# A change to a kernel

A Trainium2 kernel in raw Bass. Each change is traced through the code before it is run; then its result is given, and at the end why.

## The inputs

The reference program's inputs, by name, type and shape:

~~~text
x: float32 [12500, 16]
src: int32 [412500]
dst: int32 [412500]
edge_attr_13: float32 [412500, 13]
edge_type_8: int32 [412500]
edge_weight: float32 [412500]
L1_gnn_W1: float32 [8, 16, 16]
L1_gnn_root1: float32 [16, 16]
L1_gnn_b1: float32 [16]
L1_gnn_W2: float32 [8, 16, 16]
L1_gnn_root2: float32 [16, 16]
L1_gnn_b2: float32 [16]
L2_gnn_fnet_w1: float32 [13, 32]
L2_gnn_fnet_b1: float32 [32]
L2_gnn_fnet_w2: float32 [32, 256]
L2_gnn_fnet_b2: float32 [256]
L2_gnn_gru_w_ih: float32 [48, 16]
L2_gnn_gru_w_hh: float32 [48, 16]
L2_gnn_gru_b_ih: float32 [48]
L2_gnn_gru_b_hh: float32 [48]
~~~

## The kernel

This version passes the check below. Parts that the changes do not touch are left out, as marked.

~~~python
from contextlib import ExitStack
import concourse.bass as bass
from concourse import mybir
F32 = mybir.dt.float32
I32 = mybir.dt.int32
BF16 = mybir.dt.bfloat16
ALU = mybir.AluOpType
ACT = mybir.ActivationFunctionType
AX = mybir.AxisListType
P = 128
N, E = 12500, 412500
F = 16
R = 8
FD, HID = 13, 32
NJ = -(-N // P)
NPAD = NJ * P
C = 52
CHUNKS = 62
PAIRS = CHUNKS // 2
T = C * CHUNKS
EP = T * P
assert EP >= E and EP - E < 4 * P and NPAD > N
# ... lines 23 to 26 left out
TILES = C // Q
# ... lines 28 to 30 left out
SETS = C // SET
assert SETS % 2 == 0
BATCHES = [range(a, min(a + 4, TILES)) for a in range(0, TILES, 4)]
GATHERS = 16 * C
EPS = 1e-5
# ... lines 36 to 47 stand in the diff
        self.settle()
def loop_pairs(eng, body, steps=None, end=PAIRS):
    n0 = steps.n if steps else 0
    body(0, True)
    if steps:
        steps.per = steps.n - n0
    with eng.Fori(1, end) as t:
# ... lines 55 to 58 left out
        if steps:
            assert steps.n - n1 == steps.per
            steps.t = None
            steps.n += (end - 2) * steps.per
def gnn_kernel(nc, x, src, dst, edge_attr, edge_type, edge_weight, W1, root1, b1, W2, root2, b2,
               fw1, fb1, fw2, fb2, w_ih, w_hh, b_ih, b_hh, out):
    ctx = ExitStack()
    with ctx:
        ctx.enter_context(nc.allow_non_contiguous_dma(reason="small weights turned while they load"))
        def sb(name, shape, dt=F32):
            return ctx.enter_context(nc.sbuf_tensor(name, shape, dt))
        def ps(name, width):
# ... lines 71 to 78 stand in the diff
        xi_rows = dram("xi_rows", (EP, F))
        seg_rows = dram("seg_rows", (EP, F))
        type_rows = dram("type_rows", (EP, R))
        spread_rows = dram("spread_rows", (EP + NPAD, NE))
# ... lines 83 to 88 stand in the diff
        ROOT = sb("ROOT", [P, NJ * F])
        CNT, END, START = sb("CNT", [P, NJ]), sb("END", [P, NJ], I32), sb("START", [P, NJ], I32)
        FULL, OUTDEG, NA, NB = (sb(n, [P, NJ]) for n in ("FULL", "OUTDEG", "NA", "NB"))
        big = sb("big", [P, BIG])
        GB = [sb(f"GB{h}", [P, C * 2 * F]) for h in range(2)]
        OS = [sb(f"OS{h}", [P, C * NE]) for h in range(2)]
        IN = [sb(f"IN{h}", [P, C * F]) for h in range(2)]
        ROWS = [sb(f"ROWS{h}", [P, C * ACC]) for h in range(2)]
        IDX = [sb(f"IDX{h}", [P, C], I32) for h in range(2)]
        EDST = [sb(f"EDST{h}", [P, C], I32) for h in range(2)]
        ETYP = [sb(f"ETYP{h}", [P, C], I32) for h in range(2)]
        EWT = [sb(f"EWT{h}", [P, C]) for h in range(2)]
        KEY, DUP, KT = (sb(n, [P, C]) for n in ("KEY", "DUP", "KT"))
        LOI, HII = sb("LOI", [P, C], I32), sb("HII", [P, C], I32)
        LOB, HIB = sb("LOB", [P, C], BF16), sb("HIB", [P, C], BF16)
        TH = sb("TH", [P, C * R])
# ... lines 105 to 114 stand in the diff
        CONT_T, A_T, B_T, CARRY_T = (sb(n, [F, P]) for n in ("CONT_T", "A_T", "B_T", "CARRY_T"))
        LAST, CARRY = sb("LAST", [P, F]), sb("CARRY", [P, F])
        BD = {name: sb(f"BD_{name}", [G * F, G * w]) for name, w in
              (("rel", R * F), ("root", F), ("b2", F), ("ih", 3 * F), ("hh", 3 * F))}
        HT = sb("HT", [G * F, P])
        B1, B2 = sb("B1", [P, F]), sb("B2", [P, F])
        BIH, BHH = sb("BIH", [P, 3 * F]), sb("BHH", [P, 3 * F])
        FW1 = sb("FW1", [Q * FD, Q * HID])
        FB1 = sb("FB1", [P, 1])
        FW2IO, FW2 = sb("FW2IO", [P, F * F]), sb("FW2", [P, Q * F * F])
        AT, HIDT = sb("AT", [Q * FD, 4 * P]), sb("HIDT", [P, 4 * P])
        psW = [ps(f"psW{i}", 2 * 512) for i in range(2)]
        psM = ps("psM", 2 * 512)
        psT, psH = ps("psT", 512), ps("psH", 512)
        dst_all = big[:, 0:T].bitcast(I32)
        typ_all = big[:, T:2 * T].bitcast(I32)
        hot_w = HALF * P // 2
        hoth_w = HALF * NJ // 2
        hot_lo = [big[:, i * hot_w:(i + 1) * hot_w].bitcast(BF16).rearrange("p (c k) -> p c k", c=HALF) for i in range(2)]
# ... lines 134 to 139 stand in the diff
        den = GB[0]
        acc_in = [big[:, r * NJ * ACC:(r + 1) * NJ * ACC] for r in range(4)]
        acc_sum = big[:, 4 * NJ * ACC:5 * NJ * ACC]
        node_ext = big[:, 0:NJ * NE].rearrange("p (j k) -> p j k", j=NJ)
        type_cnt = big[:, NJ * NE:NJ * (NE + R)]
        stage = [big[:, i * G * R * F:(i + 1) * G * R * F] for i in range(2)]
        pair_tab = big[:, 0:NJ * 2 * F].rearrange("p (j k) -> p j k", j=NJ)
        prod = [big[:, i * Q * F * F:(i + 1) * Q * F * F] for i in range(3)]
        m_edge = big[:, 3 * Q * F * F:3 * Q * F * F + C * F].rearrange("p (c k) -> p c k", c=C)
        GI = big[:, 0:NJ * 3 * F].rearrange("p (j k) -> p j k", j=NJ)
        GH = big[:, NJ * 3 * F:2 * NJ * 3 * F].rearrange("p (j k) -> p j k", j=NJ)
# ... lines 151 to 154 left out
        def spread(col, n, w):
            return col.unsqueeze(2).to_broadcast([P, n, w])
        def over(row, n, w):
            return row.unsqueeze(1).to_broadcast([P, n, w])
        PASSES = ["xi", "conv1", "conv2", "edge1", "edge2", "sum3"]
        idx_ready = {q: sem(f"{q}_idx_ready") for q in PASSES}
        gathered = {q: [sem(f"{q}_gathered{h}") for h in range(2)] for q in PASSES}
# ... lines 162 to 167 stand in the diff
        accs_cleared, spread_cleared = sem("accs_cleared"), [sem(f"spread_cleared{h}") for h in range(2)]
        prepared = sem("prepared")
        dve_step = sem("dve_step")
        to_act, from_act = sem("to_act"), sem("from_act")
        table_ready, table_stored = sem("table_ready"), sem("table_stored")
        hist_in = [sem(f"hist_in{h}") for h in range(2)]
        hist_read = sem("hist_read")
        hot_ready, hot_used = sem("hot_ready"), sem("hot_used")
        types_stored = [sem(f"types_stored{h}") for h in range(2)]
        hist_done, hist_copied, hist_stored, count_in = sem("hist_done"), sem("hist_copied"), sem("hist_stored"), sem("count_in")
        totals_ready, offsets_ready = sem("totals_ready"), sem("offsets_ready")
        cont_ready, cont_turned = sem("cont_ready"), sem("cont_turned")
        last_ready, last_turned, carry_ready, carry_turned, carry_out = (
            sem(n) for n in ("last_ready", "last_turned", "carry_ready", "carry_turned", "carry_out"))
        carry_added, ends_in = sem("carry_added"), sem("ends_in")
        starts_out, first_in = sem("starts_out"), sem("first_in")
        msg_in = [sem(f"msg_in{h}") for h in range(2)]
        msg_read, msg_scanned = sem("msg_read"), sem("msg_scanned")
        key_ready, key_spread, eq_done, msg_ready, key_used = (
            sem(n) for n in ("key_ready", "key_spread", "eq_done", "msg_ready", "key_used"))
        merged, rows_ready, scat_idx_ready = sem("merged"), sem("rows_ready"), sem("scat_idx_ready")
        scattered = [sem(f"scattered{i}") for i in range(2)]
        acc_loaded, acc_used = [sem(f"acc_loaded{i}") for i in range(4)], sem("acc_used")
        lin_in, lin_turned, lin_copied, lin_mult, lin_out = (
            sem(n) for n in ("lin_in", "lin_turned", "lin_copied", "lin_mult", "lin_out"))
        rel_stored = [sem(f"rel_stored{i}") for i in range(2)]
        attr_in = [sem(f"attr_in{h}") for h in range(2)]
        attr_turned, attr_copied, hid_done, hid_relu, w_ready, w_used, m_reduced = (
            sem(n) for n in ("attr_turned", "attr_copied", "hid_done", "hid_relu", "w_ready", "w_used", "m_reduced"))
        out_ready, out_stored = sem("out_ready"), sem("out_stored")
# ... lines 198 to 200 left out
        fw2_ready, first_placed = sem("fw2_ready"), sem("first_placed")
        def hold(eng, name, s, value):
            eng.wait_ge(s, value)
            eng.sem_inc(held[name], 1)
        block = ctx.enter_context(nc.Block())
        @block.sync
# ... lines 207 to 218 stand in the diff
            def put(o, i, s=weights_in):
                sp.dma_start(o, i).then_inc(s, 16)
            def conv_weights(W, root, bias, B, s):
                for j in range(G):
                    rows = slice(j * F, (j + 1) * F)
                    put(BD["rel"][rows, j * R * F:(j + 1) * R * F].rearrange("i (r o) -> i r o", r=R),
                        W.rearrange("r i o -> i r o"), s)
                    put(BD["root"][rows, j * F:(j + 1) * F], root, s)
                if bias is not None:
                    put(B[:, :], bias.unsqueeze(0).to_broadcast([P, F]), s)
            conv_weights(W1, root1, b1, B1, weights_in)
            put(B2[:, :], b2.unsqueeze(0).to_broadcast([P, F]))
            put(BIH[:, :], b_ih.unsqueeze(0).to_broadcast([P, 3 * F]))
            put(BHH[:, :], b_hh.unsqueeze(0).to_broadcast([P, 3 * F]))
            for j in range(G):
                rows = slice(j * F, (j + 1) * F)
                put(BD["b2"][rows, j * F:(j + 1) * F], fb2.rearrange("(i o) -> i o", i=F))
                put(BD["ih"][rows, j * 3 * F:(j + 1) * 3 * F], w_ih.rearrange("o i -> i o"))
                put(BD["hh"][rows, j * 3 * F:(j + 1) * 3 * F], w_hh.rearrange("o i -> i o"))
            for q in range(Q):
                put(FW1[q * FD:(q + 1) * FD, q * HID:(q + 1) * HID], fw1)
                put(FB1[q * HID:(q + 1) * HID, :], fb1.unsqueeze(1))
                put(FW2IO[q * HID:(q + 1) * HID, :], fw2)
# ... lines 242 to 257 stand in the diff
                    hold(sp, "sp", scanned["xi"], k + 1)
# ... lines 259 to 266 stand in the diff
            for h in range(2):
                sp.wait_ge(stored["xi"][h], 16 * PAIRS)
                sp.wait_ge(types_stored[h], 16 * PAIRS)
            sp.wait_ge(hist_copied, 1)
            sp.dma_start(count_row, HIDT[0:NJ, 0:P]).then_inc(hist_stored, 16)
            sp.wait_ge(hist_stored, 16)
            sp.dma_start(CNT[:, :], count_row.rearrange("a b -> (a b)").rearrange("(p j) -> p j", p=P)).then_inc(count_in, 16)
            store_table(2, node_rows, big[:, 0:NJ * NE])
            def msg_pair(t, first):
                for h in range(2):
                    k = t * 2 + h
                    if not first:
# ... lines 279 to 286 stand in the diff
                sp.wait_ge(scattered[i], 8 * C * CHUNKS)
            for r in range(2 * SET):
                if r >= 4:
                    sp.wait_ge(acc_used, r - 3)
                sp.dma_start(acc_in[r % 4], accs[r][0:NPAD, :].rearrange("(p j) d -> p (j d)", p=P)).then_inc(acc_loaded[r % 4], 16)
# ... lines 292 to 296 left out
            def store_pass(name):
                def pair(t, first):
                    for h in range(2):
                        hold(sp, "sp", scanned[name], t * 2 + h + 1)
                        sp.dma_start(edge_cols(seg_rows, t * 2 + h, 1), OS[h][:, 0:C * F]).then_inc(stored[name][h], 16)
                return pair
            store_rel(LIN_OF["conv1"])
            loop_pairs(sp, store_pass("conv1"))
            sp.wait_ge(lin_mult, 2 * GROUPS)
            conv_weights(W2, root2, None, None, conv2_weights_in)
            store_rel(LIN_OF["conv2"])
# ... lines 308 to 314 stand in the diff
                        load(t * 2 + h + 2, h, t)
                        hold(sp, "sp", scanned[name], t * 2 + h + 1)
                        sp.dma_start(edge_cols(seg_rows, t * 2 + h, 1), OS[h][:, 0:C * F]).then_inc(stored[name][h], 16)
                for h in range(2):
                    load(h, h, 0)
                loop_pairs(sp, pair, end=PAIRS - 1)
                for h in range(2):
                    sp.wait_ge(scanned[name], CHUNKS - 1 + h)
                    sp.dma_start(edge_cols(seg_rows, CHUNKS - 2 + h, 1), OS[h][:, 0:C * F]).then_inc(stored[name][h], 16)
            store_table(3, pair_rows, big[:, 0:NJ * 2 * F])
            edge_pass("edge1", 0)
            store_table(4, pair_rows, big[:, 0:NJ * 2 * F])
# ... lines 327 to 331 left out
            sp.dma_start(out[0:full * NJ, :].rearrange("(p j) f -> p (j f)", p=full), X[0:full, :]).then_inc(out_stored, 16)
            sp.dma_start(out[full * NJ:N, :].rearrange("(a j) f -> a (j f)", a=1),
                         X[full:full + 1, 0:(N - full * NJ) * F]).then_inc(out_stored, 16)
            sp.wait_ge(out_stored, 32)
        @block.gpsimd
        def _(pool):
            nc.gpsimd.memset(EDGES[:, 0:1], -2).then_inc(held["pool"], 1)
            nc.gpsimd.memset(EDGES[:, 1:2], -1).then_inc(held["pool"], 1)
# ... lines 340 to 342 left out
            pool.sem_inc(iota_done, 1)
            def gather(rows, w, slot, c, idx):
                return nc.gpsimd.indirect_dma_start(
                    out=slot[:, c * w:(c + 1) * w], out_offset=None, in_=rows[:, :],
                    in_offset=bass.IndirectOffsetOnAxis(ap=idx, axis=0))
            def scatter(rows, w, slot, c, idx, op=ALU.bypass):
                return nc.gpsimd.indirect_dma_start(
                    out=rows[:, :], out_offset=bass.IndirectOffsetOnAxis(ap=idx, axis=0),
                    in_=slot[:, c * w:(c + 1) * w], in_offset=None, compute_op=op)
            def gather_pass(name, rows, w, freed):
                def pair(t, first):
                    for h in range(2):
                        k = t * 2 + h
                        hold(pool, "pool", idx_ready[name], k + 1)
                        if not first:
                            if freed is None:
# ... lines 359 to 361 left out
                        for c in range(C):
                            gather(rows, w, GB[h], c, IDX[h][:, c:c + 1]).then_inc(gathered[name][h], 16)
                return pair
            carries = [0]
            def finish_segments(name, rows, w, dest):
                carries[0] += 1
                n = carries[0]
                pool.wait_ge(carry_out, n)
                for h in range(2):
                    pool.wait_ge(types_stored[h] if name == "types" else stored[name][h], 16 * PAIRS)
                scatter(rows, w, CARRY, 0, FIRSTROW[:, 0:1], ALU.add).then_inc(carry_added, 16)
# ... lines 373 to 378 stand in the diff
            for h in range(2):
                pool.wait_ge(spread_cleared[h], 16 * PAIRS)
            pool.wait_ge(table_stored, 32)
            gather(node_rows, NE, FIRST, 0, DST0[:, 0:1]).then_inc(first_in, 16)
            for j in range(NJ):
                scatter(spread_rows, NE, big, j, START[:, j:j + 1]).then_inc(starts_out, 16)
            def scatter_pair(t, first):
                for h in range(2):
                    hold(pool, "pool", rows_ready, t * 2 + h + 1)
                    hold(pool, "pool", scat_idx_ready, t * 2 + h + 1)
                    for g in range(SETS):
# ... lines 390 to 392 left out
                        for q in range(SET):
                            c = g * SET + q
                            scatter(accs[(g % 2) * SET + q], ACC, ROWS[h], c, IDX[h][:, c:c + 1], ALU.add)\
# ... lines 396 to 411 left out
        def _(act):
            asked = [0]
            lins = [0]
            def function(o, i, f, **kw):
                asked[0] += 1
                act.wait_ge(to_act, asked[0])
                nc.scalar.activation(o, i, f, **kw).then_inc(from_act, 1)
            def index_pass(name, table):
                def pair(t, first):
                    for h in range(2):
                        if not first:
                            hold(act, "act", gathered[name][h], t * GATHERS)
                        nc.scalar.copy(IDX[h][:, :], table[:, bass.ds((t * 2 + h) * C, C)]).then_inc(idx_ready[name], 1)
                return pair
            def linear(dest, staged=None):
                w = {"rel": R * F, "root": F, "b2": F, "ih": 3 * F, "hh": 3 * F}[LIN[lins[0]]]
                for g in range(GROUPS):
                    n = lins[0] * GROUPS + g + 1
                    act.wait_ge(lin_turned, n)
                    nc.scalar.copy(HT[:, :], psT[0:G * F, 0:P]).then_inc(lin_copied, 1)
                    act.wait_ge(lin_mult, n)
                    if staged is not None and staged * GROUPS // 2 + g // 2 > 0:
                        act.wait_ge(rel_stored[g % 2], 16 * (staged * GROUPS // 2 + g // 2))
                    parts = 2 if G * w > 512 else 1
                    for i in range(parts):
# ... lines 437 to 439 left out
                            o = o[:, i * pw:(i + 1) * pw]
                        elif len(o.shape) == 3:
                            s = s.rearrange("p (j k) -> p j k", j=G)
                        last = nc.scalar.copy(o, s)
# ... lines 444 to 449 stand in the diff
                    k = t * 2 + h
                    if not first:
                        for i in range(2):
                            hold(act, "act", scattered[i], t * 16 * C - (1 - h) * 8 * C)
# ... lines 454 to 461 left out
            function(NB[:, :], NA[:, :], ACT.Sqrt)
# ... lines 463 to 467 left out
            function(NB[:, :], NA[:, :], ACT.Ln)
            function(NB[:, :], NA[:, :], ACT.Sqrt)
            def edge_pass(name, n):
                def index(k, h):
                    return nc.scalar.copy(IDX[h][:, :], SRC[:, bass.ds(k * C, C)]).then_inc(idx_ready[name], 1)
                def chunk(t, h):
                    for b, tiles in enumerate(BATCHES):
                        at = ((n * CHUNKS + h) * len(BATCHES) + b + 1) + t * 2 * len(BATCHES)
                        w = len(tiles) * P
                        hold(act, "act", attr_turned, at)
                        nc.scalar.copy(AT[:, 0:w], psT[0:Q * FD, 0:w]).then_inc(attr_copied, 1)
                        hold(act, "act", hid_done, at)
                        nc.scalar.activation(HIDT[:, 0:w], psH[:, 0:w], ACT.Relu, bias=FB1[:, 0:1]).then_inc(hid_relu, 1)
# ... lines 481 to 497 left out
            function(NB[:, :], NA[:, :], ACT.Sqrt)
            function(NB[:, :], NA[:, :], ACT.Sqrt)
            loop_pairs(act, index_pass("sum3", SRC))
            function(NB[:, :], NA[:, :], ACT.Sqrt)
        @block.tensor
        def _(pe):
# ... lines 504 to 507 left out
            nc.tensor.matmul(psH[0:NJ, 0:P], LOWER[:, 0:NJ], NONE_HOT[:, :], start=True, stop=False)
            def hist_pair(t, first):
                for h in range(2):
                    for b in range(2):
                        n = t * 4 + (h * 2 + b + 1)
                        hold(pe, "pe", hot_ready, n)
                        for c in range(HALF):
# ... lines 515 to 520 stand in the diff
            loop_pairs(pe, hist_pair)
            nc.tensor.matmul(psH[0:NJ, 0:P], LOWER[:, 0:NJ], NONE_HOT[:, :], start=False, stop=True)\
                .then_inc(hist_done, 1)
            pe.wait_ge(totals_ready, 1)
            nc.tensor.matmul(psH[:, 0:1], UPPER[:, :], SMALL[:, 0:1], start=True, stop=True).then_inc(offsets_ready, 1)
            def finish_segments(w):
                ends[0] += 1
                pe.wait_ge(last_ready, ends[0])
                nc.tensor.transpose(psT[0:w, 0:P], LAST[:, 0:w], IDENT[:, :]).then_inc(last_turned, 1)
                pe.wait_ge(carry_ready, ends[0])
                nc.tensor.transpose(psT[:, P:P + w], CARRY_T[0:w, :], IDENT[0:w, 0:w]).then_inc(carry_turned, 1)
            finish_segments(R)
            def merge_pair(t, first):
                for h in range(2):
                    k = t * 2 + h
                    hold(pe, "pe", key_ready, k + 1)
                    for g in range(TILES):
# ... lines 538 to 540 left out
                        for q in range(Q):
                            mm = nc.tensor.matmul(psW[g % 2][:, q * P:(q + 1) * P] if (h * TILES + g) % 2 == g % 2 else
                                                  psW[1 - g % 2][:, q * P:(q + 1) * P],
                                                  KEY[:, g * Q + q:g * Q + q + 1].to_broadcast([P, P]), IDENT[:, :],
# ... lines 545 to 555 left out
            def linear(source):
                name = LIN[lins[0]]
                w = G * {"rel": R * F, "root": F, "b2": F, "ih": 3 * F, "hh": 3 * F}[name]
                for g in range(GROUPS):
# ... lines 560 to 562 left out
                    nc.tensor.transpose(psT[0:G * F, 0:P], source[:, g * G * F:(g + 1) * G * F], IDENT[:, :]).then_inc(lin_turned, 1)
# ... lines 564 to 583 left out
            def edge_pass(n):
                def pair(t, first):
                    for h in range(2):
                        hold(pe, "pe", attr_in[h], t * 16 + (n * PAIRS + 1) * 16)
                        for b, tiles in enumerate(BATCHES):
                            at = ((n * CHUNKS + h) * len(BATCHES) + b) + t * 2 * len(BATCHES)
# ... lines 590 to 599 left out
                            nc.tensor.matmul(psH[:, 0:w], FW1[:, :], AT[:, 0:w], start=True, stop=True).then_inc(hid_done, 1)
# ... lines 601 to 622 left out
        def _(dve):
            v = nc.vector
            st = Steps(dve, dve_step)
            asked, tables, ends, lin_asked, lin_done = [0], [0], [0], [0], [0]
            def ask():
                dve.wait_ge(dve_step, st.n)
                dve.sem_inc(to_act, 1)
                asked[0] += 1
                dve.wait_ge(from_act, asked[0])
            def signal(s):
                dve.wait_ge(dve_step, st.n)
                dve.sem_inc(s, 1)
# ... lines 635 to 637 left out
            X3, H3, TA3, TB3, AGG3 = (node3(t) for t in (X, H, TA, TB, AGG))
            def layer_norm():
                st.do(v.tensor_reduce(NA[:, :], X3, AX.X, ALU.add))
                st.do(v.tensor_scalar(NA[:, :], NA[:, :], 1.0 / F, None, ALU.mult))
                st.do(v.tensor_tensor(TA3, X3, spread(NA[:, :], NJ, F), ALU.subtract))
                st.do(v.tensor_tensor(TB[:, :], TA[:, :], TA[:, :], ALU.mult))
                st.do(v.tensor_reduce(NA[:, :], TB3, AX.X, ALU.add))
                st.do(v.tensor_scalar(NA[:, :], NA[:, :], 1.0 / F, EPS, ALU.mult, ALU.add))
                ask()
                st.do(v.reciprocal(NA[:, :], NB[:, :]))
                st.do(v.tensor_tensor(TA3, TA3, spread(NA[:, :], NJ, F), ALU.mult))
                st.do(v.tensor_scalar(H[:, :], TA[:, :], 0.0, None, ALU.max))
            dve.wait_ge(iota_done, 1)
            for w in BD.values():
                st.did(v.memset(w[:, :], 0.0))
# ... lines 653 to 658 stand in the diff
            signal(zero_ready)
            st.did(v.tensor_copy(COLB[:, :], COLF[:, :]))
            st.did(v.tensor_scalar(IDENT[:, :], COLF[:, :], ROWF[:, 0:1], None, ALU.is_equal))
            st.did(v.tensor_scalar(LOWER[:, :], COLF[:, :], ROWF[:, 0:1], None, ALU.is_lt))
# ... lines 663 to 668 stand in the diff
            st.do(v.tensor_scalar(TA[:, :], H[:, :], -1.0 / 5.0, 1.0, ALU.mult, ALU.add))
            st.do(v.tensor_tensor(TA[:, :], TA[:, :], H[:, :], ALU.mult))
            st.do(v.scalar_tensor_tensor(out=TA[:, :], in0=H[:, :], scalar=1.0, in1=TA[:, :], op0=ALU.subtract, op1=ALU.mult))
# ... lines 672 to 678 stand in the diff
            st.did(v.tensor_tensor(NORM[:, :], dst_all, dst_all[:, 0:1].to_broadcast([P, T]), ALU.is_equal))
            st.did(v.tensor_copy(DST0[:, :], dst_all[:, 0:1]))
            st.settle()
            st.did(v.tensor_tensor(RIDX[:, :], RIDX[:, :], typ_all, ALU.add))
            st.did(v.tensor_tensor(SMALL[:, 1:2], dst_all[:, 0:1], EDGES[:, 1:2], ALU.is_equal))
            st.did(v.tensor_tensor(SMALL[:, 2:3], EDGES[:, 0:1], EDGES[:, 1:2], ALU.is_equal))
            st.did(v.tensor_reduce(SMALL[:, 3:4], NORM[:, :], AX.X, ALU.add))
            st.settle()
            st.did(v.tensor_scalar(SMALL[:, 4:5], ROWF[:, :], float(T), -1.0, ALU.mult, ALU.add))
            st.did(v.tensor_tensor(SMALL[:, 2:3], SMALL[:, 1:2], SMALL[:, 2:3], ALU.mult))
            st.settle()
            st.did(v.tensor_tensor(FIRSTROW[:, :], SMALL[:, 3:4], SMALL[:, 4:5], ALU.add))
            st.did(v.tensor_copy(CO16[:, :], SMALL[:, 1:2].to_broadcast([P, F])))
            st.did(v.tensor_copy(A16[:, :], SMALL[:, 2:3].to_broadcast([P, F])))
            st.settle()
            signal(cont_ready)
            dve.wait_ge(cont_turned, 1)
            st.did(v.tensor_copy(CONT_T[:, :], psT[0:F, 0:P]))
            st.did(v.tensor_copy(A_T[:, :], psT[0:F, P:2 * P]))
            st.settle()
# ... lines 699 to 703 left out
            st.settle()
            signal(fw2_ready)
# ... lines 706 to 712 left out
            def hist_pair(t, first):
                for h in range(2):
# ... lines 715 to 723 left out
                    dve.sem_inc(hist_read, 1)
                    for b in range(2):
# ... lines 726 to 728 left out
                        st.did(v.tensor_tensor(hot_lo[b], over(COLB[:, :], HALF, P), spread(LOB[:, sl], HALF, P), ALU.is_equal))
                        v.tensor_tensor(hot_hi[b], over(COLB[:, 0:NJ], HALF, NJ), spread(HIB[:, sl], HALF, NJ),
                                        ALU.is_equal).then_inc(hot_ready, 1)
# ... lines 732 to 738 left out
            st.do(v.tensor_copy(HIDT[0:NJ, 0:P], psH[0:NJ, 0:P]))
            signal(hist_copied)
            def finish_segments(name, w, dest):
# ... lines 742 to 745 left out
                signal(last_ready)
                dve.wait_ge(last_turned, n)
                st.did(v.memset(B_T[:, 0:1], 0.0))
                st.did(v.tensor_tensor(B_T[0:w, 1:P], psT[0:w, 0:P - 1], CONT_T[0:w, 1:P], ALU.mult))
                st.settle()
                st.do(v.tensor_tensor_scan(CARRY_T[0:w, :], A_T[0:w, :], B_T[0:w, :], 0.0, ALU.mult, ALU.add))
                signal(carry_ready)
                dve.wait_ge(carry_turned, n)
                st.do(v.tensor_copy(CARRY[:, 0:w], psT[:, P:P + w]))
                signal(carry_out)
# ... lines 756 to 768 stand in the diff
            st.did(v.tensor_scalar(NB[:, :], ROWF[:, 0:1].to_broadcast([P, NJ]), float(NJ), float(EP), ALU.mult, ALU.add))
            st.settle()
            st.do(v.tensor_tensor(NB[:, :], NB[:, :], COLF[:, 0:NJ], ALU.add))
            st.do(v.tensor_tensor(NA[:, :], NA[:, :], NB[:, :], ALU.subtract))
            st.do(v.tensor_tensor(NA[:, :], NA[:, :], FULL[:, :], ALU.mult))
            st.do(v.tensor_tensor(START[:, :], NA[:, :], NB[:, :], ALU.add))
# ... lines 775 to 778 left out
            st.settle()
            signal(table_ready)
            dve.wait_ge(starts_out, 16 * NJ)
            dve.wait_ge(first_in, 16)
            st.did(v.tensor_copy(KT[:, :], ROWF[:, 0:1].to_broadcast([P, C])))
            st.did(v.memset(msg[:, :, F:ACC], 1.0))
            st.settle()
            def msg_pair(t, first):
                for h in range(2):
                    k = t * 2 + h
                    st.settle()
                    hold(dve, "dve", msg_in[h], (t + 1) * 64)
# ... lines 791 to 796 left out
                    st.did(v.tensor_copy(KEY[:, :], SRC[:, bass.ds(k * C, C)]))
                    st.settle()
                    dve.sem_inc(key_ready, 1)
# ... lines 800 to 818 left out
                    dve.sem_inc(msg_read, 1)
                    for g in range(TILES):
# ... lines 821 to 823 left out
                        v.tensor_tensor(meq[:, gs, :], bank, spread(KEY[:, gs], Q, P), ALU.is_equal).then_inc(eq_done, 1)
# ... lines 825 to 828 left out
                    dve.sem_inc(msg_ready, 1)
# ... lines 830 to 836 left out
                    v.tensor_tensor(IDX[h][:, :], DUP[:, :], KEY[:, :], ALU.add).then_inc(scat_idx_ready, 1)
# ... lines 838 to 882 left out
            def edge_pass(name, n):
                def mult(t, h, g):
                    at = t * 2 * TILES + (n * CHUNKS + h) * TILES + g
# ... lines 886 to 890 left out
                    v.tensor_tensor(prod[g % 3].rearrange("p (c o i) -> p c o i", c=Q, o=F), bank, xs, ALU.mult).then_inc(w_used, 1)
                def reduce(t, h, g):
                    hold(dve, "dve", w_used, t * 2 * TILES + (n * CHUNKS + h) * TILES + g + 1)
                    v.tensor_reduce(m_edge[:, g * Q:(g + 1) * Q, :], prod[g % 3].rearrange("p (c o i) -> p c o i", c=Q, o=F),
                                    AX.X, ALU.add).then_inc(m_reduced, 1)
# ... lines 896 to 956 left out
def kernel(**inputs):
# ... lines 958 to 964 left out
    arrays, args = {}, []
    for name in _INS:
# ... lines 967 to 971 left out
        args.append(nc.dram_tensor(f"in_{name}_dram", a.shape, _mybir.dt.from_np(a.dtype), kind="ExternalInput").ap())
# ... lines 973 to 976 left out
~~~

## The check

Each version is built for the chip and then run in the instruction-level simulator with its race detector on. The run must end, and the outputs must be finite and agree with the reference within bounds. A version can fail by a data race, a semaphore race, a deadlock, NaN or inf, wrong values, a read of memory that it has not written, or a refusal by the build. The simulator fills memory that was never written with NaN and refuses most reads of bytes that still belong to an earlier tile. The race detector takes semaphore waits and drains, with what follows from them, as order. Queue order serves between TensorE's matmuls and transposes, except in the row-tile case below; on another engine it does not order a compute instruction's write after an earlier compute instruction's read, whatever the distance. It also counts as data races, when nothing orders them, two engines on one PSUM bank and 32-partition quadrant, reads included; two matmuls from different row tiles of one tiling mode into one bank and quadrant; and two Pool instructions in which different Q7 cores both read or both write the same 16 partitions, the cores being counted from each operand's start partition. A wait on an engine's compute instruction covers its earlier compute instructions. Most reads of SBUF or PSUM bytes last written under another tensor's name are refused, padding included.

## Change 1, to the kernel above

~~~diff
--- before.py
+++ after.py
@@ -36,12 +36,12 @@
 BIG = 9408
 class Steps:
     def __init__(self, eng, sem):
-        self.eng, self.sem, self.n, self.t, self.per = eng, sem, 0, None, 0
+        self.eng, self.sem, self.n, self.t, self.per, self.peeled = eng, sem, 0, None, 0, True
     def did(self, ins):
         ins.then_inc(self.sem, 1)
         self.n += 1
     def settle(self):
-        at = self.n if self.t is None else self.t * self.per + (self.n - self.per)
+        at = self.n if self.t is None else self.t * self.per + (self.n - self.per * self.peeled)
         self.eng.wait_ge(self.sem, at)
     def do(self, ins):
         self.did(ins)
@@ -71,8 +71,8 @@
             return ctx.enter_context(nc.psum_tensor(name, [P, width], F32))
         def sem(name):
             return ctx.enter_context(nc.semaphore(name))
-        def dram(name, shape):
-            return nc.dram_tensor(name, shape, F32).ap()
+        def dram(name, shape, dt=F32):
+            return nc.dram_tensor(name, shape, dt).ap()
         h_rows = dram("h_rows", (NPAD, F))
         rel_rows = dram("rel_rows", (NPAD * R, F))
         pair_rows = dram("pair_rows", (NPAD, 2 * F))
@@ -83,6 +83,11 @@
         node_rows = dram("node_rows", (NPAD, NE))
         count_row = dram("count_row", (NJ, P))
         accs = [dram(f"acc{r}", (NPAD + P, ACC)) for r in range(2 * SET)]
+        given = {"src": src, "dst": dst, "type": edge_type, "weight": edge_weight, "attr": edge_attr}
+        ordered = {"src": dram("ordered_src", (EP, 1), I32), "dst": dram("ordered_dst", (EP, 1), I32),
+                   "type": dram("ordered_type", (EP, 1), I32), "weight": dram("ordered_weight", (EP, 1)),
+                   "attr": dram("ordered_attr", (EP, FD))}
+        next_rows = dram("next_rows", (NPAD + P, 1))
         SRC, RIDX = sb("SRC", [P, T], I32), sb("RIDX", [P, T], I32)
         SAME, NORM = sb("SAME", [P, T]), sb("NORM", [P, T])
         X, H, TA, TB, AGG = (sb(n, [P, NJ * F]) for n in ("X", "H", "TA", "TB", "AGG"))
@@ -105,10 +110,14 @@
         ROWI, COLI = sb("ROWI", [P, 1], I32), sb("COLI", [P, P], I32)
         ROWF, COLF = sb("ROWF", [P, 1]), sb("COLF", [P, P])
         COLB = sb("COLB", [P, P], BF16)
-        NONE_HOT = sb("NONE_HOT", [P, P])
+        NONE_HOT, ONE = sb("NONE_HOT", [P, P]), sb("ONE", [P, 1])
         IDENT, LOWER, UPPER = sb("IDENT", [P, P]), sb("LOWER", [P, P]), sb("UPPER", [P, P])
         EDGES = sb("EDGES", [P, 4], I32)
         SMALL = sb("SMALL", [P, 16])
+        UNSORTED = sb("UNSORTED", [1, 1], I32)
+        COLUMN = {n: sb(f"COLUMN_{n}", [P, FD if n == "attr" else 1], F32 if n in ("weight", "attr") else I32) for n in given}
+        COLKEY, NEXT, NEWNEXT = sb("COLKEY", [P, 1]), sb("NEXT", [P, 1]), sb("NEWNEXT", [P, 1])
+        PLACE, NEXTROW = sb("PLACE", [P, 1], I32), sb("NEXTROW", [P, 1], I32)
         FIRSTROW, DST0 = sb("FIRSTROW", [P, 1], I32), sb("DST0", [P, 1], I32)
         FIRST = sb("FIRST", [P, NE])
         CO16, A16 = sb("CO16", [P, F]), sb("A16", [P, F])
@@ -134,6 +143,7 @@
         hot_hi = [big[:, 2 * hot_w + i * hoth_w:2 * hot_w + (i + 1) * hoth_w].bitcast(BF16)
                   .rearrange("p (c k) -> p c k", c=HALF) for i in range(2)]
         zeros = TB[:, 0:C * NE]
+        col_eq, col_low = big[:, 2 * T:2 * T + P], big[:, 2 * T + P:2 * T + 2 * P]
         meq = big[:, 0:C * P].rearrange("p (c k) -> p c k", c=C)
         meq_low = big[:, C * P:C * P + Q * P].rearrange("p (c k) -> p c k", c=Q)
         msg = big[:, C * P + Q * P:C * P + Q * P + C * ACC].rearrange("p (c k) -> p c k", c=C)
@@ -162,6 +172,12 @@
         scanned = {q: sem(f"{q}_scanned") for q in PASSES}
         stored = {q: [sem(f"{q}_stored{h}") for h in range(2)] for q in PASSES}
         held = {e: sem(f"held_{e}") for e in ("pool", "act", "pe", "dve", "sp")}
+        dst_in, spoiled, unsorted_sum, unsorted_known = (
+            sem(n) for n in ("dst_in", "spoiled", "unsorted_sum", "unsorted_known"))
+        order_next, order_turn, order_in, order_key, order_keys, order_spread, order_got, order_placed, order_put, \
+            order_step, order_totals, order_offsets, order_starts = (
+                sem(f"order_{n}") for n in ("next", "turn", "in", "key", "keys", "spread", "got", "placed", "put",
+                                            "step", "totals", "offsets", "starts"))
         edges_in, x_in, weights_in = sem("edges_in"), sem("x_in"), sem("weights_in")
         conv2_weights_in = sem("conv2_weights_in")
         iota_done, consts_ready, zero_ready = sem("iota_done"), sem("consts_ready"), sem("zero_ready")
@@ -207,12 +223,12 @@
         def _(sp):
             def by_part(a):
                 return a.rearrange("(p c) -> p c", p=P)
-            sp.dma_start(SRC[:, :], by_part(src)).then_inc(edges_in, 16)
-            sp.dma_start(dst_all, by_part(dst)).then_inc(edges_in, 16)
-            sp.dma_start(typ_all, by_part(edge_type)).then_inc(edges_in, 16)
+            def load_dst(a, s):
+                sp.dma_start(dst_all, by_part(a)).then_inc(s, 16)
+                sp.dma_start(EDGES[1:P, 0:1], by_part(a)[0:P - 1, 0:1]).then_inc(s, 16)
+                sp.dma_start(EDGES[1:P, 1:2], by_part(a)[0:P - 1, T - 1:T]).then_inc(s, 16)
             sp.wait_ge(iota_done, 1)
-            sp.dma_start(EDGES[1:P, 0:1], by_part(dst)[0:P - 1, 0:1]).then_inc(edges_in, 16)
-            sp.dma_start(EDGES[1:P, 1:2], by_part(dst)[0:P - 1, T - 1:T]).then_inc(edges_in, 16)
+            load_dst(dst, dst_in)
             sp.dma_start(X[:, :], x.rearrange("(p j) f -> p (j f)", p=P)).then_inc(x_in, 16)
             sp.wait_ge(zero_ready, 1)
             n = 0
@@ -242,16 +258,29 @@
             def store_table(n, rows, tile):
                 sp.wait_ge(table_ready, n)
                 sp.dma_start(rows.rearrange("(p j) d -> p (j d)", p=P), tile).then_inc(table_stored, 16)
-            def edge_cols(a, k, w):
-                return a.rearrange("(p c) d -> p c d", p=P)[:, bass.ds(k * C, C), :].rearrange("p c d -> p (c d)") if w else \
-                    a.rearrange("(p c) -> p c", p=P)[:, bass.ds(k * C, C)]
+            def edge_cols(a, k, w=1):
+                if len(a.shape) == 1:
+                    return by_part(a)[:, bass.ds(k * C, C)]
+                return a.rearrange("(p c) d -> p c d", p=P)[:, bass.ds(k * C, C), :].rearrange("p c d -> p (c d)")
+            def load_edges(loads, k=None):
+                def put_all(arrays):
+                    for tile, name, s in loads:
+                        a = arrays[name]
+                        if k is None:
+                            a = by_part(a) if len(a.shape) == 1 else by_part(a.rearrange("e d -> (e d)"))
+                        else:
+                            a = edge_cols(a, k)
+                        sp.dma_start(tile, a).then_inc(s, 16)
+                with sp.If(unsorted > 0):
+                    put_all(ordered)
+                with sp.Else():
+                    put_all(given)
             def xi_pair(t, first):
                 for h in range(2):
                     k = t * 2 + h
                     if not first:
                         hold(sp, "sp", hist_read, k - 1)
-                    sp.dma_start(EDST[h][:, :], edge_cols(dst, k, 0)).then_inc(hist_in[h], 16)
-                    sp.dma_start(ETYP[h][:, :], edge_cols(edge_type, k, 0)).then_inc(hist_in[h], 16)
+                    load_edges([(EDST[h][:, :], "dst", hist_in[h]), (ETYP[h][:, :], "type", hist_in[h])], k)
                     sp.dma_start(edge_cols(spread_rows[0:EP, :], k, 1), zeros).then_inc(spread_cleared[h], 16)
                 for h in range(2):
                     k = t * 2 + h
@@ -259,8 +288,33 @@
                     sp.dma_start(edge_cols(type_rows, k, 1), OS[h][:, 0:C * R]).then_inc(types_stored[h], 16)
                     hold(sp, "sp", gathered["xi"][h], (t + 1) * GATHERS)
                     sp.dma_start(edge_cols(xi_rows, k, 1), GB[h][:, 0:C * F]).then_inc(stored["xi"][h], 16)
+            sp.wait_ge(unsorted_known, 1)
+            unsorted = nc.sync.value_load(UNSORTED[0:1, 0:1], min_val=0, max_val=1)
+            sp.wait_ge(zero_ready, 2)
+            with sp.If(unsorted > 0):
+                sp.dma_start(next_rows[0:NPAD, :].rearrange("(p j) d -> p (j d)", p=P), zeros[:, 0:NJ]).then_inc(order_next, 16)
+                sp.wait_ge(order_next, 16)
+                sp.sem_inc(order_turn, 1)
+                for run in range(2):
+                    names = list(given) if run else ["dst"]
+                    with sp.Fori(0, T) as t:
+                        hold(sp, "sp", order_turn, t + 1 + run * (T + 1))
+                        for name in names:
+                            a = given[name]
+                            a = a.rearrange("(p c) d -> p c d", p=P) if len(a.shape) == 2 else a.rearrange("(p c d) -> p c d", p=P, d=1)
+                            sp.dma_start(COLUMN[name][:, :], a[:, bass.ds(t, 1), :].rearrange("p c d -> p (c d)")).then_inc(order_in, 16)
+                    if run == 0:
+                        sp.wait_ge(order_turn, T + 1)
+                        sp.dma_start(CNT[:, :], next_rows[0:NPAD, :].rearrange("(p j) d -> p (j d)", p=P)).then_inc(order_next, 16)
+                        sp.wait_ge(order_starts, 1)
+                        sp.dma_start(next_rows[0:NPAD, :].rearrange("(p j) d -> p (j d)", p=P), NA[:, :]).then_inc(order_next, 16)
+                        sp.wait_ge(order_next, 48)
+                        sp.sem_inc(order_turn, 1)
+                sp.wait_ge(order_turn, 2 * T + 2)
+                load_dst(ordered["dst"].rearrange("e d -> (e d)"), spoiled)
+                sp.wait_ge(spoiled, 48)
+            load_edges([(SRC[:, :], "src", edges_in), (typ_all, "type", edges_in)])
             store_table(1, h_rows, H[:, :])
-            sp.wait_ge(zero_ready, 2)
             loop_pairs(sp, xi_pair)
             for r in range(2 * SET):
                 sp.dma_start(accs[r].rearrange("(p j) d -> p j d", p=P), over(zeros[:, 0:ACC], NJ + 1, ACC)).then_inc(accs_cleared, 16)
@@ -279,8 +333,7 @@
                         hold(sp, "sp", msg_read, k - 1)
                     sp.dma_start(GB[h][:, 0:C * NE], edge_cols(spread_rows[0:EP, :], k, 1)).then_inc(msg_in[h], 16)
                     sp.dma_start(IN[h][:, :], edge_cols(xi_rows, k, 1)).then_inc(msg_in[h], 16)
-                    sp.dma_start(EWT[h][:, :], edge_cols(edge_weight, k, 0)).then_inc(msg_in[h], 16)
-                    sp.dma_start(ETYP[h][:, :], edge_cols(edge_type, k, 0)).then_inc(msg_in[h], 16)
+                    load_edges([(EWT[h][:, :], "weight", msg_in[h]), (ETYP[h][:, :], "type", msg_in[h])], k)
             sp.wait_ge(starts_out, 16 * NJ)
             loop_pairs(sp, msg_pair)
             for i in range(2):
@@ -308,7 +361,7 @@
             loop_pairs(sp, store_pass("conv2"))
             def edge_pass(name, n):
                 def load(k, h, t):
-                    sp.dma_start(IN[h][:, 0:C * FD], edge_cols(edge_attr, k, 1)).then_inc(attr_in[h], 16)
+                    load_edges([(IN[h][:, 0:C * FD], "attr", attr_in[h])], k)
                 def pair(t, first):
                     for h in range(2):
                         hold(sp, "sp", attr_turned, (t * 2 + h + 1) * len(BATCHES) + n * CHUNKS * len(BATCHES))
@@ -373,6 +426,21 @@
                 pool.wait_ge(carry_added, 16 * n)
                 for j in range(NJ):
                     gather(rows, w, dest, j, END[:, j:j + 1]).then_inc(ends_in, 16)
+            pool.wait_ge(unsorted_known, 1)
+            unsorted = nc.gpsimd.value_load(UNSORTED[0:1, 0:1], min_val=0, max_val=1)
+            with pool.If(unsorted > 0):
+                for run in range(2):
+                    with pool.Fori(0, T) as t:
+                        hold(pool, "pool", order_keys, t + 1 + run * T)
+                        gather(next_rows, 1, NEXT, 0, COLUMN["dst"][:, 0:1]).then_inc(order_got, 16)
+                        hold(pool, "pool", order_placed, t + 1 + run * T)
+                        scatter(next_rows, 1, NEWNEXT, 0, NEXTROW[:, 0:1]).then_inc(order_put, 16)
+                        if run:
+                            for name, a in ordered.items():
+                                scatter(a, a.shape[1], COLUMN[name], 0, PLACE[:, 0:1]).then_inc(order_put, 16)
+                        per = 16 * (1 + run * len(ordered))
+                        hold(pool, "pool", order_put, t * per + per + 16 * T * run)
+                        pool.sem_inc(order_turn, 1)
             pool.wait_ge(table_stored, 16)
             loop_pairs(pool, gather_pass("xi", h_rows, F, None))
             finish_segments("types", type_rows, R, type_cnt)
@@ -444,6 +512,7 @@
                     last.then_inc(lin_out, 1)
                 lins[0] += 1
             function(NB[:, :], NA[:, :], ACT.Sqrt)
+            act.wait_ge(edges_in, 32)
             loop_pairs(act, index_pass("xi", SRC))
             def merge_pair(t, first):
                 for h in range(2):
@@ -515,6 +584,19 @@
                             mm = nc.tensor.matmul(psH[0:NJ, 0:P], hot_hi[b][:, c, :], hot_lo[b][:, c, :],
                                                   start=False, stop=False, skip_group_check=True)
                         mm.then_inc(hot_used, 1)
+            pe.wait_ge(unsorted_sum, 1)
+            nc.tensor.matmul(psT[0:1, 0:1], SMALL[:, 6:7], ONE[:, :], start=True, stop=True).then_inc(unsorted_sum, 1)
+            pe.wait_ge(unsorted_known, 1)
+            unsorted = nc.tensor.value_load(UNSORTED[0:1, 0:1], min_val=0, max_val=1)
+            with pe.If(unsorted > 0):
+                for run in range(2):
+                    with pe.Fori(0, T) as t:
+                        hold(pe, "pe", order_keys, t + 1 + run * T)
+                        nc.tensor.matmul(psT[:, 0:P], COLKEY[:, 0:1].to_broadcast([P, P]), IDENT[:, :],
+                                         start=True, stop=True).then_inc(order_spread, 1)
+                    if run == 0:
+                        pe.wait_ge(order_totals, 1)
+                        nc.tensor.matmul(psT[:, 0:1], UPPER[:, :], SMALL[:, 0:1], start=True, stop=True).then_inc(order_offsets, 1)
             pe.wait_ge(cont_ready, 1)
             nc.tensor.matmul(psT[0:F, 0:P], CO16[:, :], IDENT[:, :], start=True, stop=True)
             nc.tensor.matmul(psT[0:F, P:2 * P], A16[:, :], IDENT[:, :], start=True, stop=True).then_inc(cont_turned, 1)
@@ -653,6 +735,7 @@
             st.did(v.memset(FW1[:, :], 0.0))
             st.did(v.memset(FW2[:, :], 0.0))
             st.did(v.memset(NONE_HOT[:, :], 0.0))
+            st.did(v.memset(ONE[:, :], 1.0))
             st.did(v.tensor_copy(ROWF[:, :], ROWI[:, :]))
             st.did(v.tensor_copy(COLF[:, :], COLI[:, :]))
             st.settle()
@@ -663,6 +746,15 @@
             st.did(v.tensor_scalar(UPPER[:, :], COLF[:, :], ROWF[:, 0:1], None, ALU.is_gt))
             st.settle()
             signal(consts_ready)
+            dve.wait_ge(dst_in, 16 * 3)
+            st.did(v.tensor_tensor(NORM[:, 1:T], dst_all[:, 0:T - 1], dst_all[:, 1:T], ALU.is_gt))
+            st.did(v.tensor_tensor(NORM[:, 0:1], EDGES[:, 1:2], dst_all[:, 0:1], ALU.is_gt))
+            st.settle()
+            st.do(v.tensor_reduce(SMALL[:, 6:7], NORM[:, :], AX.X, ALU.max))
+            signal(unsorted_sum)
+            dve.wait_ge(unsorted_sum, 2)
+            st.do(v.tensor_scalar(UNSORTED[:, :], psT[0:1, 0:1], 1.0, None, ALU.min))
+            signal(unsorted_known)
             dve.wait_ge(x_in, 16)
             layer_norm()
             signal(table_ready)
@@ -672,7 +764,53 @@
             st.do(v.scalar_tensor_tensor(out=X[:, :], in0=TA[:, :], scalar=0.1, in1=X[:, :], op0=ALU.add, op1=ALU.add))
             st.do(v.memset(TB[:, :], 0.0))
             signal(zero_ready)
-            dve.wait_ge(edges_in, 16 * 5)
+            def starts(step, where, asked, answered):
+                step.do(v.memset(FULL[:, :], 1.0))
+                step.do(v.tensor_tensor_scan(NA[:, :], FULL[:, :], CNT[:, :], 0.0, ALU.mult, ALU.add))
+                step.do(v.tensor_copy(SMALL[:, 0:1], NA[:, NJ - 1:NJ]))
+                dve.sem_inc(asked, 1)
+                dve.wait_ge(answered, 1)
+                step.do(v.tensor_copy(SMALL[:, 5:6], where))
+                step.do(v.tensor_scalar(NA[:, :], NA[:, :], SMALL[:, 5:6], None, ALU.add))
+            dve.wait_ge(unsorted_known, 1)
+            unsorted = nc.vector.value_load(UNSORTED[0:1, 0:1], min_val=0, max_val=1)
+            with dve.If(unsorted > 0):
+                od = Steps(dve, order_step)
+                od.peeled = False
+                for run in range(2):
+                    n0 = od.n
+                    od.per = 9
+                    with dve.Fori(0, T) as t:
+                        od.t = t
+                        hold(dve, "dve", order_in, (t * 80 + 80 + 16 * T) if run else (t * 16 + 16))
+                        v.tensor_copy(COLKEY[:, :], COLUMN["dst"][:, :]).then_inc(order_key, 1)
+                        hold(dve, "dve", order_key, t + 1 + run * T)
+                        dve.sem_inc(order_keys, 1)
+                        hold(dve, "dve", order_spread, t + 1 + run * T)
+                        od.do(v.tensor_scalar(col_eq, psT[:, 0:P], COLKEY[:, 0:1], None, ALU.is_equal))
+                        od.did(v.tensor_tensor(col_low, col_eq, LOWER[:, :], ALU.mult))
+                        od.did(v.tensor_reduce(SMALL[:, 9:10], col_eq, AX.X, ALU.add))
+                        od.settle()
+                        od.do(v.tensor_reduce(SMALL[:, 10:11], col_low, AX.X, ALU.add))
+                        hold(dve, "dve", order_got, t * 16 + 16 + 16 * T * run)
+                        od.did(v.tensor_tensor(PLACE[:, :], NEXT[:, :], SMALL[:, 10:11], ALU.add))
+                        od.did(v.tensor_tensor(NEWNEXT[:, :], NEXT[:, :], SMALL[:, 9:10], ALU.add))
+                        od.did(v.tensor_scalar(SMALL[:, 11:12], SMALL[:, 10:11], 1.0, None, ALU.min))
+                        od.did(v.scalar_tensor_tensor(out=SMALL[:, 12:13], in0=ROWF[:, :], scalar=float(NPAD), in1=COLKEY[:, :],
+                                                      op0=ALU.add, op1=ALU.subtract))
+                        od.settle()
+                        od.do(v.tensor_tensor(SMALL[:, 12:13], SMALL[:, 12:13], SMALL[:, 11:12], ALU.mult))
+                        v.tensor_tensor(NEXTROW[:, :], SMALL[:, 12:13], COLKEY[:, :], ALU.add).then_inc(order_placed, 1)
+                    assert od.n - n0 == od.per
+                    od.t = None
+                    od.n += (T - 1) * od.per
+                    if run == 0:
+                        dve.wait_ge(order_next, 32)
+                        starts(od, psT[:, 0:1], order_totals, order_offsets)
+                        od.do(v.tensor_tensor(NA[:, :], NA[:, :], CNT[:, :], ALU.subtract))
+                        dve.sem_inc(order_starts, 1)
+                dve.wait_ge(spoiled, 48)
+            dve.wait_ge(edges_in, 16 * 2)
             st.did(v.memset(SAME[:, 0:1], 0.0))
             st.did(v.tensor_tensor(SAME[:, 1:T], dst_all[:, 1:T], dst_all[:, 0:T - 1], ALU.is_equal))
             st.did(v.tensor_scalar(RIDX[:, :], SRC[:, :], float(R), None, ALU.mult))
@@ -756,13 +894,7 @@
                 dve.wait_ge(ends_in, 16 * NJ * n)
                 st.do(v.tensor_tensor(node3(dest, w), node3(dest, w), spread(FULL[:, :], NJ, w), ALU.mult))
             dve.wait_ge(count_in, 16)
-            st.do(v.memset(FULL[:, :], 1.0))
-            st.do(v.tensor_tensor_scan(NA[:, :], FULL[:, :], CNT[:, :], 0.0, ALU.mult, ALU.add))
-            st.do(v.tensor_copy(SMALL[:, 0:1], NA[:, NJ - 1:NJ]))
-            signal(totals_ready)
-            dve.wait_ge(offsets_ready, 1)
-            st.do(v.tensor_copy(SMALL[:, 5:6], psH[:, 0:1]))
-            st.do(v.tensor_scalar(NA[:, :], NA[:, :], SMALL[:, 5:6], None, ALU.add))
+            starts(st, psH[:, 0:1], totals_ready, offsets_ready)
             st.did(v.tensor_scalar(END[:, :], NA[:, :], -1.0, 0.0, ALU.add, ALU.max))
             st.did(v.tensor_tensor(NA[:, :], NA[:, :], CNT[:, :], ALU.subtract))
             st.did(v.tensor_scalar(FULL[:, :], CNT[:, :], 1.0, None, ALU.min))
~~~

### Trace

1. Diff in order.
- `Steps` gains `peeled`; `settle` multiplies `per` by it.
- `dram` takes a dtype; new DRAM `ordered_*` and `next_rows`.
- New SBUF `ONE`, `UNSORTED`, `COLUMN_*`, `COLKEY`, `NEXT`, `NEWNEXT`, `PLACE`, `NEXTROW`; `col_eq`/`col_low` in `big`.
- 17 new semaphores.
- SP: `load_dst` on `dst_in`, `load_edges` with If/Else, an ordering branch, `store_table(1)` moved after `zero_ready` 2.
- Pool: value load and ordering branch. ACT: wait on `edges_in` 32. PE: a 1x1 matmul into psT, then a branch.
- DVE: `ONE`, the sortedness test, `starts`, a branch, `edges_in` 32 in place of 80.

2. `Steps`. For `st`, `peeled` is True, so `per * True` is the old value and every old wait is unchanged. For `od`, `peeled` is False and the wait is t*9 + n. Steps per trip: `col_eq` 1, `col_low` 2, first reduce 3, second reduce 4, `PLACE` 5, `NEWNEXT` 6, the min 7, the fused op 8, the product 9. That agrees with `od.per = 9`. After run 0, n = 9 + 3223*9 = 9T, which is the true count. Run 1 starts from 9T plus the steps of `starts` and of the subtract after it, and t*9 + n still counts right.

3. Names and space. T = 3224, so `big` columns 6448 to 6704 hold `col_eq` and `col_low`, below 9408. They miss `dst_all` (0:T) and `typ_all` (T:2T). SBUF growth is about 120 bytes of data per partition, small. The order tuple has 13 names and 13 targets. Printed semaphores number about 120 before and under 140 after, against the 256 on the core, of which some are reserved.

4. Sortedness test. Who writes `EDGES` and `dst_all` before DVE reads them? `sp.wait_ge(iota_done, 1)` puts the three DMAs of `load_dst` behind Pool's memsets. DVE has `dve.wait_ge(dst_in, 16 * 3)`, the full 48, so all three have landed. `NORM[:, 1:T]` and `NORM[:, 0:1]` cover all T columns, then `settle`, then the max into `SMALL[:, 6:7]` with its own settle. Row 0 compares -1 with its first dst and gives 0. No NaN can enter.

5. The PE sum. DVE's `signal(unsorted_sum)` raises it to 1 after every step has completed, `ONE` among them. PE waits 1, runs a [P,1] by [P,1] matmul with start=True, and that raises it to 2. DVE waits 2. Can anything else meet that wait? Only one DVE increment and one PE increment exist, and the second follows the first. psH holds an open group, but psT is another tensor in another bank. DVE reads one PSUM input into SBUF int32 through `min` with 1.0, which is legal.

6. `UNSORTED`. DVE writes it, settles, then increments `unsorted_known`. SP, Pool and PE each wait for 1 before their `value_load`; DVE waits too. There is no later writer. PE's next psT write comes after `cont_ready` (or `order_keys`), both later than DVE's settled read of psT.

7. Which branch runs? The earlier version had no ordering and computed segments from equal neighbours, so it needs dst in order, and it passes; the wrapper is not changed. Its sorting or padding lines are left out. If the data reach the kernel sorted, the value is 0 and Else runs on SP, while Pool, PE and DVE skip their branches.

8. Sorted path, deadlock. DVE: test, `x_in`, `layer_norm` with one `ask`, `table_ready`, `zero_ready` 2, value load, skip, wait `edges_in` 32. SP: `unsorted_known`, `zero_ready` 2, two loads giving 32, then `store_table(1)`. ACT answers the one `ask` before `act.wait_ge(edges_in, 32)`. Pool waits `unsorted_known`, then `table_stored` 16. PE waits `unsorted_known`, then `cont_ready`. Every wait looks to something earlier; no circle.

9. Does the moved `store_table(1)` let H change under it? Between `table_ready` and `zero_ready` the printed DVE lines only read H, writing TA, X and TB. The next user of the stored rows is the gather pass behind `table_stored`; after that come segment results that need those gathers. The race detector has an order through that chain.

10. SRC. ACT's `index_pass` reads SRC; formerly its order with the load came from elsewhere. It now has its own wait of 32, both loads complete. DVE reads `SRC` and `typ_all` behind the same total. `EDGES` and `dst_all`, dropped from the total, are covered by `dst_in`.

11. Looped loads. For a 1-D input, `edge_cols(a, k)` gives [P, 52], as before. Attr is 2-D and gives [P, 52*13], matching `IN[h][:, 0:C * FD]`. Either branch of `load_edges` increments the same semaphores equally: `hist_in` 32 per chunk, `msg_in` 64 with the two plain DMAs, `attr_in` 16. The DVE and PE waits keep their values. `unsorted` is bound in SP's function before any call of the closure.

12. `starts(st, psH[:, 0:1], totals_ready, offsets_ready)`. `step.do` settles, then `dve.sem_inc(asked, 1)`, which equals the removed `signal`. The order memset, scan, copy, ask, copy, add matches the removed lines, and `END` follows. Nothing is lost.

13. The branch if dst is unsorted. `order_turn`: SP gives 1, Pool T, SP 1, Pool T; waits are t+1, then T+1, then T+2 at t = 0 of run 1, then 2T+2. `order_in`: first trip 16, last 16T; run 1 first 80 + 16T, last 96T, with five loads per trip. `order_put`: run 0 16 per trip; run 1 96 per trip on top of 16T. `order_next`: 16, 32, 48, the last only after `order_starts`. All agree.

14. Its data. `psT[m, n]` = key n; duplicates go to row NPAD + p through the min, so each scatter into `next_rows` has unique indices below NPAD + P, and several equal keys leave row key to the first partition with `NEWNEXT` = NEXT + total. `NEXT` is gathered before the scatter is allowed by `order_placed`. COLUMN, COLKEY and NEXT are rewritten only after `order_put` passes through `order_turn`. `od.settle` stands before each dependent read. After run 0, NA = inclusive sum less CNT, the true start.

15. Can large counts hurt? `order_in` ends at 96*3224 = 309504 and `order_put` at 361088, far above other counts here (25792). The values arise at run time in a branch that sorted data do not enter. This remains a doubt.

16. Other build doubts: If/Else within `Fori`, and value loads on PE and DVE. No printed rule refuses them.

17. Weighing. No fault was found on the path that sorted inputs take. The riskiest new access is the read of `UNSORTED` by four engines, closed by `unsorted_known`, raised only after DVE's settle; next is ACT's read of SRC, closed by its `edges_in` wait. The forecast is a pass, with residual risk in the builder's handling of branches and large waits.

Verdict before the run: it passes the check (chance of passing: 77 in 100).

### Result

The version passed the check.

## Why change 1 passed

A near version read memory that it had not written, or went out of bounds:

~~~text
RuntimeError: Attempt to read data for sbuf tensor SRC (id: 6) accessed memory that's uninitialized
~~~

From that version to this one:

~~~diff
--- before.py
+++ after.py
@@ -513,4 +513,5 @@
                 lins[0] += 1
             function(NB[:, :], NA[:, :], ACT.Sqrt)
+            act.wait_ge(edges_in, 32)
             loop_pairs(act, index_pass("xi", SRC))
             def merge_pair(t, first):
~~~

The riskiest access is ACT's read of `SRC`: `index_pass("xi", SRC)` copies columns of it into `IDX[h]`, and on the first trip it holds for nothing. The change moves the load of `SRC` behind `sp.wait_ge(unsorted_known, 1)` and `sp.wait_ge(zero_ready, 2)`. ACT, however, is released by the first `ask()` in `layer_norm`, which DVE runs before it signals `zero_ready` the second time. So `to_act` no longer says anything about `SRC`.

The line that keeps the version right is `act.wait_ge(edges_in, 32)`. `load_edges` raises `edges_in` by 16 for `SRC` and 16 for `typ_all` in whichever branch runs. Those two are its only increments, so 32 means that both loads have landed. The near version lacks exactly this line, and its message names a read of uninitialized `SRC`; the reader is likely this ACT copy.

In the earlier kernel the `SRC` DMA was issued on SP before the `X` DMA. The printed chain to ACT was `x_in`, DVE, `to_act`, with no wait on the earlier load. The Trainium skill's page on DMA says that completion is not first in, first out per issuing engine. The new wait is the full count that the page asks for.

The trace in hindsight. The forecast was right. Step 10 decided it: `act.wait_ge(edges_in, 32)` closes ACT's read of `SRC`. Its words on the former order, "came from elsewhere", were a guess; the printed lines offer only the chain through `x_in` and `to_act`.

Step 3 is false in "about 120 bytes of data": the new tiles take 4 + 4 + 68 + 12 + 8 = 96 bytes per partition.

Step 7 rests on the left-out wrapper for sorted data. The build settles step 16's doubt about branches and value loads. Step 15 gives 25792 as the level of the other counts, but `order_got` in the same branch ends at 32 * 3224 = 103168. Its doubt about large counts stays open unless the ordering branch ran, which the result does not show.

To carry over. To keep such a change safe: when a load is moved behind new waits, list every engine that reads its tile and check that each is still ordered behind the load, for example by a path from the load's full completion count; a wait on a different DMA issued earlier on the same queue does not supply that order.
